# A change to a kernel

A Trainium2 kernel in raw Bass. Each change is traced through the code before it is run; then its result is given, and at the end why.

## The inputs

The reference program's inputs, by name, type and shape:

~~~text
L0_attn_x: float32 [2, 2048, 256]
L0_attn_w_attn: float32 [256, 768]
L0_attn_w_proj: float32 [256, 256]
L0_attn_lambda_q1: float32 [8]
L0_attn_lambda_q2: float32 [8]
L0_attn_lambda_k1: float32 [8]
L0_attn_lambda_k2: float32 [8]
L0_attn_gamma: float32 [16]
L0_ffn_gate_w: float32 [8, 256]
L0_ffn_beta: float32 [8]
L0_ffn_gate_proj_w: float32 [8, 256, 512]
L0_ffn_up_proj_w: float32 [8, 256, 512]
L0_ffn_down_proj_w: float32 [8, 512, 256]
L0_ffn_shared_gate_w: float32 [1, 256, 512]
L0_ffn_shared_up_w: float32 [1, 256, 512]
L0_ffn_shared_down_w: float32 [1, 512, 256]
L1_attn_in_proj_w: float32 [1024, 256]
L1_attn_conv_w: float32 [512, 1, 4]
L1_attn_conv_b: float32 [512]
L1_attn_x_proj_w: float32 [48, 512]
L1_attn_dt_proj_w: float32 [512, 16]
L1_attn_dt_proj_b: float32 [512]
L1_attn_A_log: float32 [512, 16]
L1_attn_D_skip: float32 [512]
L1_attn_out_proj_w: float32 [256, 512]
L1_ffn_k0: bool [512, 1024]
L1_ffn_k1: bool [1024, 1024]
L1_ffn_k2: bool [1024, 256]
L1_ffn_s0: float32 []
L1_ffn_s1: float32 []
L1_ffn_s2: float32 []
~~~

## The kernel

This version passes the check below. Parts that the changes do not touch are left out, as marked.

~~~python
import numpy as np
import concourse.bass as bass
from concourse import mybir
from contextlib import ExitStack
F32 = mybir.dt.float32
BF16 = mybir.dt.bfloat16
F16 = mybir.dt.float16
U32 = mybir.dt.uint32
U8 = mybir.dt.uint8
ACT = mybir.ActivationFunctionType
ALU = mybir.AluOpType
AX = mybir.AxisListType
P = 128
BATCH, T, D = 2, 2048, 256
N = BATCH * T
BLK = 512
NBLK = N // BLK
BPB = T // BLK
TPB = BLK // P
NT = N // P
KD = D // P
HEADS, HD = 16, 8
VD = 2 * HD
E, M = 8, 512
NE = E + 1
EPS = 1e-5
CREDIT = 1
LAMBDA_INIT = 0.2
# ... lines 29 to 35 stand in the diff
CT = DI // P
NS = 16
NTAP = 4
RANK = 16
F1 = 1024
I32 = mybir.dt.int32
REG = N + P
# ... lines 43 to 45 left out
TT = NT + RT
def credited(ctx, nc, sems, name):
    sems.append(ctx.enter_context(nc.semaphore(name)))
    return sems[-1]
class Chain:
    def __init__(self, eng, sem, per_turn=0):
        self.eng, self.sem, self.per, self.n, self.base = eng, sem, per_turn, 0, 0
    def turn(self, base):
        self.base, self.n = base, 0
    def mark(self, ins):
        ins.then_inc(self.sem, 1)
        self.n += 1
    def wait(self):
        self.eng.wait_ge(self.sem, self.base + self.n + CREDIT)
    def after(self, ins):
        self.mark(ins)
        self.wait()
    def end(self):
        assert self.n == self.per, (self.n, self.per)
def phase_norm_qkv(nc, io, keep, dram):
    with ExitStack() as ctx:
        sb = lambda name, shape, dt=F32: ctx.enter_context(nc.sbuf_tensor(name, shape, dt))
        ps = lambda name, shape, dt=F32: ctx.enter_context(nc.psum_tensor(name, shape, dt))
        sems = []
        sem = lambda name: credited(ctx, nc, sems, name)
# ... lines 71 to 79 left out
        region = sb("region", [P, E])
        before = sb("before", [P, P])
# ... lines 82 to 92 left out
        parts = sb("parts", [P, 2, 3, BLK], BF16)
# ... lines 94 to 105 left out
        count = sb("count", [P, E])
# ... lines 107 to 121 left out
        psV = ps("psV", [P, TPB, D])
# ... lines 123 to 145 left out
        parts_out = [sem(f"a_parts_out{s}") for s in range(2)]
# ... lines 147 to 150 left out
        dchain = sem("a_dchain")
        pchain = sem("a_pchain")
        iota_ready = sem("a_iota_ready")
        block = ctx.enter_context(nc.Block())
        CH = 52
        @block.sync
        def _(sp):
# ... lines 158 to 161 left out
            sp.dma_start(beta[:], io["beta"].partition_broadcast(P)).then_inc(w_in, 16)
            x_blk = io["x"].rearrange("(n j p) d -> n p j d", p=P, j=TPB)
            sp.dma_start(x[:], x_blk[0]).then_inc(x_in, 16)
            def stores(b, q):
                blk = b * BPB + q
# ... lines 167 to 179 stand in the diff
                    sp.wait_ge(x_free, blk + 1 + CREDIT)
                    sp.dma_start(dram["rows"][bass.ds(blk * BLK + E * REG, BLK), :]
                                 .rearrange("(j p) d -> p j d", p=P), xn[:]).then_inc(xn_out, 16)
                    sp.dma_start(x[:], io["x"][bass.ds((blk + 1) % NBLK * BLK, BLK), :]
                                 .rearrange("(j p) d -> p j d", p=P)).then_inc(x_in, 16)
# ... lines 185 to 191 stand in the diff
                row = sp.value_load(tail[0:1, e:e + 1], min_val=e * REG, max_val=e * REG + N)
                sp.dma_start(dram["rows"][bass.ds(row, P), :], zeros[:]).then_inc(tail_out, 16)
            sp.wait_ge(tail_out, 16 * E + CREDIT)
        @block.gpsimd
        def _(pool):
            c = Chain(pool, pchain)
            c.after(pool.memset(keep["ident"][:], 0.0))
            c.after(pool.affine_select(out=keep["ident"][:], in_=keep["ident"][:], compare_op=ALU.not_equal, fill=1.0,
                                       base=0, pattern=[[-1, P]], channel_multiplier=1))
            c.mark(pool.iota(iota_u[:, 0:E], pattern=[[1, E]], base=0, channel_multiplier=0))
# ... lines 202 to 209 left out
            pool.affine_select(out=before[:], in_=before[:], compare_op=ALU.is_gt, fill=0.0, base=0,
                               pattern=[[1, P]], channel_multiplier=-1).then_inc(consts, 1)
# ... lines 212 to 221 left out
        def _(dve):
# ... lines 223 to 227 left out
            with dve.Fori(0, NBLK) as blk:
# ... lines 229 to 265 left out
                c.mark(dve.tensor_copy(keep["hot"][:, bass.ds(blk, 1)].rearrange("p o k j e -> p (o k j e)"),
# ... lines 267 to 270 left out
                    if j < TPB - 1:
                        c.after(ins)
                ins.then_inc(both_ready, 1)
# ... lines 274 to 280 stand in the diff
                    c.after(dve.tensor_tensor(rest[:, 1], rest[:, 0], parts[:, s, 1], ALU.subtract))
                    dve.tensor_copy(parts[:, s, 2], rest[:, 1]).then_inc(parts_ready[s], 1)
                cut(0)
                dve.wait_ge(ranked, blk + 1 + CREDIT)
                c.after(dve.tensor_tensor(place[:], psK[:], region[:].unsqueeze(1).to_broadcast([P, TPB, E]), ALU.add))
                for w, src in enumerate((place, sig)):
                    c.mark(dve.tensor_tensor(pick[:, w].rearrange("p k j e -> p k (j e)"),
                                             hot[:].rearrange("p k j e -> p k (j e)"),
                                             src[:].rearrange("p j e -> p (j e)").unsqueeze(1)
# ... lines 290 to 346 left out
        def _(act):
# ... lines 348 to 357 left out
            with act.Fori(0, BATCH) as b:
                with act.Fori(0, BPB) as q:
# ... lines 360 to 378 left out
                    act.copy(keep["v"][:, b, :, bass.ds(q * TPB, TPB), :].rearrange("p h j d -> p j h d"),
                             psV[:].rearrange("p j (h d) -> p j h d", h=HEADS)).then_inc(v_free, 1)
        @block.tensor
        def _(pe):
# ... lines 383 to 427 left out
def phase_experts(nc, io, keep, dram):
    with ExitStack() as ctx:
        sb = lambda name, shape, dt=F32: ctx.enter_context(nc.sbuf_tensor(name, shape, dt))
        ps = lambda name, shape, dt=F32: ctx.enter_context(nc.psum_tensor(name, shape, dt))
        sems = []
        sem = lambda name: credited(ctx, nc, sems, name)
# ... lines 434 to 462 left out
        def known(i, lo, hi=TT):
            return not isinstance(i, int) or lo <= i < hi
        def at(table, i):
# ... lines 466 to 469 left out
        def _(sp):
            for s in sems:
                sp.sem_inc(s, CREDIT)
            def load(i, s):
                row = sp.value_load(at(keep["table"][0:1, 1], i), min_val=0, max_val=E * REG + N - P)
                if known(i, 2):
                    sp.wait_ge(x_turned, i - 1 + CREDIT)
                sp.dma_start(x[:, s], dram["rows"][bass.ds(row, P), :]).then_inc(x_in[s], 16)
            def store(i, s):
                sp.wait_ge(y_ready, i + 1 + CREDIT)
                rows = slice(i * P, (i + 1) * P) if isinstance(i, int) else bass.ds(i * P, P)
                sp.dma_start(dram["y"][rows, :], y[:, s]).then_inc(y_out[s], 16)
# ... lines 482 to 490 left out
        def _(act):
# ... lines 492 to 505 left out
        def _(dve):
# ... lines 507 to 524 left out
        def _(pe):
# ... lines 526 to 563 left out
def score_steps():
    out = []
    for c in range(BPB):
        for st in range(TPB * c + TPB):
            r = st - TPB * c
# ... lines 569 to 612 stand in the diff
        o2 = sb("o2", [P, ST_T, VD])
        lam_in = sb("lam_in", [P, 4, HD])
        lam_w = sb("lam_w", [P, 2, HD])
        lam_s = sb("lam_s", [P, 2])
# ... lines 617 to 769 stand in the diff
            dve.wait_ge(lam_load, 64 + CREDIT)
            lv = lam_in[:].rearrange("p (m w) d -> p m w d", w=2)
            lc.after(dve.tensor_tensor(lam_w[:], lv[:, :, 0], lv[:, :, 1], ALU.mult))
            lc.after(dve.tensor_reduce(lam_s[:], lam_w[:], AX.X, ALU.add))
            dve.wait_ge(lam_exp, 1 + CREDIT)
            lc.after(dve.tensor_tensor(lam[:, 0:1], lam_e[:, 0:1], lam_e[:, 1:2], ALU.subtract))
            dve.tensor_scalar(lam[:, 1:2], lam[:, 0:1], LAMBDA_INIT, None, ALU.add).then_inc(lam_ready, 1)
            for u in range(2):
                lc.mark(dve.memset(vaug[u][:, :, VD + 1:VW], 0.0))
                ins = dve.memset(vaug[u][:, :, VD:VD + 1], 1.0)
# ... lines 780 to 934 stand in the diff
        ps = lambda name, shape, dt=F32: ctx.enter_context(nc.psum_tensor(name, shape, dt))
        sems = []
        sem = lambda name: credited(ctx, nc, sems, name)
# ... lines 938 to 940 left out
        sq = sb("sq", [P, HEADS, TPB, VD])
        ss = sb("ss", [P, HEADS, TPB])
        var = sb("var", [P, HEADS, TPB])
# ... lines 944 to 950 left out
        index = sb("index", [P, 2, TPB], I32)
# ... lines 952 to 993 left out
        def _(sp):
# ... lines 995 to 997 left out
            for g in range(P // VD):
                sp.dma_start(gamma[g * VD:(g + 1) * VD, :], io["gamma"].unsqueeze(1)).then_inc(w_in, 16)
            with sp.Fori(0, NBLK) as blk:
                rows = lambda t: t[bass.ds(blk * BLK, BLK), :].rearrange("(j p) d -> p j d", p=P)
                sp.wait_ge(xf_ready, blk + CREDIT)
                sp.dma_start(x[:], rows(io["x"])).then_inc(in_x, 16)
                sp.dma_start(f[:], rows(dram["y"])).then_inc(in_x, 16)
                sp.wait_ge(x1_ready, blk + 1 + CREDIT)
                sp.dma_start(rows(dram["x1"]), x1[:]).then_inc(x1_out, 16)
# ... lines 1007 to 1009 left out
        def _(pool):
            pool.memset(pcarry[:], 0.0).then_inc(pool_set, 1)
            pool.wait_ge(pool_set, 1 + CREDIT)
            with pool.Fori(0, NBLK) as blk:
                pool.wait_ge(index_ready, blk + 1 + CREDIT)
                pool.tensor_tensor(pcarry[:, 0:1], pcarry[:, 0:1], pcarry[:, 0:1], ALU.mult)
                for k in range(2):
                    for j in range(TPB):
                        pool.indirect_dma_start(routed[:, k, j, :], None, dram["y"],
                                                bass.IndirectOffsetOnAxis(index[:, k, j:j + 1], 0)).then_inc(gathered, 16)
# ... lines 1020 to 1025 left out
        def _(act):
# ... lines 1027 to 1051 left out
        def _(dve):
            CH = 22
            dve.wait_ge(w_in, 16 * (1 + P // VD) + CREDIT)
# ... lines 1055 to 1060 left out
            SQ, CH = 3, 19
# ... lines 1062 to 1067 left out
            def head_squares(n):
# ... lines 1069 to 1073 left out
                dve.tensor_scalar(var[:], ss[:], 1.0 / VD, EPS, ALU.mult, ALU.add).then_inc(var_ready, 1)
# ... lines 1075 to 1149 left out
def phase_state_space(nc, io, keep, dram, out):
    with ExitStack() as ctx:
        sb = lambda name, shape, dt=F32: ctx.enter_context(nc.sbuf_tensor(name, shape, dt))
        ps = lambda name, shape, dt=F32: ctx.enter_context(nc.psum_tensor(name, shape, dt))
        sems = []
        sem = lambda name: credited(ctx, nc, sems, name)
# ... lines 1156 to 1158 left out
        UNITS = NS * CT
# ... lines 1160 to 1217 left out
        weights = sem("d_weights")
# ... lines 1219 to 1259 left out
        INPUTS = [("xz", e) for e in range(ET)] + [("xd", 0)] + [("dt", c) for c in range(CT)]
# ... lines 1261 to 1294 left out
        ITEMS = [(0, kind, e) for kind, e in INPUTS]
        for blk in range(NBLK):
# ... lines 1297 to 1302 left out
        PLACE = {item: (n % 2, n // 2 + 1) for n, item in enumerate(ITEMS)}
# ... lines 1304 to 1352 left out
            def freed(nb, kind, e):
                s, n = PLACE[(nb, kind, e)]
                sp.wait_ge(free[s], n + CREDIT)
# ... lines 1356 to 1523 left out
        def _(dve):
# ... lines 1525 to 1546 left out
            def cut_x(nb, k):
                dve.wait_ge(xh_ready, nb + 1 + CREDIT)
                dve.tensor_tensor(xl[:, k], xT[:, k], xh[:, k], ALU.subtract).then_inc(xl_ready, 1)
# ... lines 1550 to 1565 left out
            def cut_bc(nb, step):
                v, R = nb % 2, 2 * NS
                s = PLACE[(nb, "xd", 0)][0]
                if step == 0:
# ... lines 1570 to 1575 left out
                    dve.tensor_tensor(bc_rest[:], psW[s][0:R, :], bc[0:R, v], ALU.subtract).then_inc(bc_cut, 1)
# ... lines 1577 to 1580 left out
                if step == 2:
                    dve.wait_ge(xchain, 3 * nb + 2 + CREDIT)
                    dve.tensor_tensor(bc_rest[:], bc_rest[:], bc_mid[:], ALU.subtract).then_inc(xchain, 1)
# ... lines 1584 to 1607 left out
            def add_skip(nb, c):
                dve.wait_ge(y_added, UNITS * nb + SEG * (c // PAIR + 1) + CREDIT)
                dve.scalar_tensor_tensor(out=xs[:, nb % 2, c], in0=xs[:, nb % 2, c], scalar=vec[:, 2, c:c + 1],
                                         in1=psY[c % PAIR][:], op0=ALU.mult, op1=ALU.add).then_inc(yg_ready, 1)
            def low_part(nb, kind, f):
# ... lines 1613 to 1615 left out
                dve.scalar_tensor_tensor(out=lo[:, f], in0=psW[s][:], scalar=0.0, in1=hi[:, f],
                                         op0=ALU.max, op1=ALU.subtract).then_inc(free[s], 1)
# ... lines 1618 to 1685 left out
        def _(pe):
            pe.wait_ge(weights, 16 * LOADS + CREDIT)
# ... lines 1688 to 1719 left out
            def freed(nb, kind, e):
                s, n = PLACE[(nb, kind, e)]
                pe.wait_ge(free[s], n + CREDIT)
            def input_products(nb, kind, e, lo, hi):
                s, dst = place(nb, kind, e, lo == 0)
# ... lines 1725 to 1740 left out
            def sign_products(nb, kind, f, lo, hi):
                s, dst = place(nb, kind, f, lo == 0)
# ... lines 1743 to 1766 left out
            def out_products(nb, j, lo, hi):
                s, dst = place(nb, "out", j, lo == 0)
# ... lines 1769 to 1789 left out
            def add_state(g):
# ... lines 1791 to 1794 left out
                pe.matmul(psY[c % PAIR][:], ident[:], hc[:, g % CR], start=(s == 0), stop=(s == NS - 1),
                          skip_group_check=True).then_inc(y_added, 1)
# ... lines 1797 to 1815 left out
def build(nc, io, out):
    with ExitStack() as ctx:
        scratch = lambda name, shape, dt=F32: nc.dram_tensor(name, shape, dt, kind="Internal").ap()
        dram = {
# ... lines 1820 to 1826 stand in the diff
        sb = lambda c, name, shape, dt=F32: c.enter_context(nc.sbuf_tensor(name, shape, dt))
        keep = {
            "ident": sb(ctx, "ident", [P, P]),
            "moe_w": ctx.enter_context(nc.semaphore("moe_w")),
        }
        with ExitStack() as attn:
            keep["c"] = sb(attn, "c_all", [P, NBLK, 2 * TPB])
            keep["yslot"] = sb(attn, "yslot_all", [P, NBLK, 2 * TPB], I32)
            keep["v"] = sb(attn, "v_all", [P, BATCH, HEADS, ST_T, VD])
# ... lines 1836 to 1876 left out
~~~

## The check

Each version is built for the chip and then run in the instruction-level simulator with its race detector on. The run must end, and the outputs must be finite and agree with the reference within bounds. A version can fail by a data race, a semaphore race, a deadlock, NaN or inf, wrong values, a read of memory that it has not written, or a refusal by the build. The simulator fills memory that was never written with NaN and refuses most reads of bytes that still belong to an earlier tile. The race detector takes semaphore waits and drains, with what follows from them, as order. Queue order serves between TensorE's matmuls and transposes, except in the row-tile case below; on another engine it does not order a compute instruction's write after an earlier compute instruction's read, whatever the distance. It also counts as data races, when nothing orders them, two engines on one PSUM bank and 32-partition quadrant, reads included; two matmuls from different row tiles of one tiling mode into one bank and quadrant; and two Pool instructions in which different Q7 cores both read or both write the same 16 partitions, the cores being counted from each operand's start partition. A wait on an engine's compute instruction covers its earlier compute instructions. Most reads of SBUF or PSUM bytes last written under another tensor's name are refused, padding included.

## Change 1, to the kernel above

~~~diff
--- before.py
+++ after.py
@@ -29,7 +29,6 @@
 NEG = -1e30
 ST_T = T // P
 NH = BATCH * HEADS
-KQ = 9 * HD
 VW = 32
 OC = VD + 1
 DI = 512
@@ -167,13 +166,10 @@
                 for f in range(4):
                     sp.wait_ge(parts_ready[f % 2], 2 * blk + f // 2 + 1 + CREDIT)
                     maps = slice(f % 2 * HEADS, (f % 2 + 1) * HEADS)
-                    if f < 2:
-                        for x in range(3):
-                            sp.dma_start(dram["q"][b, maps, x, :, bass.ds(q * BLK, BLK)], parts[:, f % 2, x])\
-                              .then_inc(parts_out[f % 2], 16)
-                    else:
-                        sp.dma_start(dram["k"][b, maps, :, :, bass.ds(q * BLK, BLK)]
-                                     .rearrange("n d x t -> (n d) x t"), parts[:, f % 2]).then_inc(parts_out[f % 2], 16)
+                    rows = dram["q" if f < 2 else "k"]
+                    for x in range(3):
+                        sp.dma_start(rows[b, maps, x, :, bass.ds(q * BLK, BLK)], parts[:, f % 2, x])\
+                          .then_inc(parts_out[f % 2], 16)
             with sp.Fori(0, BATCH) as b:
                 with sp.Fori(0, BPB) as q:
                     blk = b * BPB + q
@@ -185,7 +181,7 @@
                     stores(b, q)
             sp.wait_ge(x_in, 16 * NBLK + 16 + CREDIT)
             for s in range(2):
-                sp.wait_ge(parts_out[s], 64 * NBLK + CREDIT)
+                sp.wait_ge(parts_out[s], 96 * NBLK + CREDIT)
             sp.wait_ge(xn_out, 16 * NBLK + CREDIT)
             sp.wait_ge(tail_ready, 1 + CREDIT)
             for e in range(E):
@@ -274,7 +270,7 @@
                 def cut(f):
                     s = f % 2
                     dve.wait_ge(qf_ready[s], 2 * blk + f // 2 + 1 + CREDIT)
-                    dve.wait_ge(parts_out[s], 64 * blk + f // 2 * 48 + CREDIT)
+                    dve.wait_ge(parts_out[s], 96 * blk + f // 2 * 48 + CREDIT)
                     c.after(dve.tensor_copy(parts[:, s, 0], qf[:, s]))
                     c.after(dve.tensor_tensor(rest[:, 0], qf[:, s], parts[:, s, 0], ALU.subtract))
                     c.after(dve.tensor_copy(parts[:, s, 1], rest[:, 0]))
@@ -569,44 +565,46 @@
             first = c == 0 and st == 1
             out.append((c, st, 0 if r < 0 or first else P * r, first))
     return out
-def max_units():
+def max_items():
     return [(a, i, ch, min(BLK, P * (i + 1) - BLK * ch))
-            for a in range(2) for i in range(ST_T) for ch in range(i // TPB + 1)]
+            for i in range(ST_T) for ch in range(i // TPB + 1) for a in range(2)]
 def phase_attention(nc, io, keep, dram):
     with ExitStack() as ctx:
         sb = lambda name, shape, dt=F32: ctx.enter_context(nc.sbuf_tensor(name, shape, dt))
         ps = lambda name, shape, dt=F32: ctx.enter_context(nc.psum_tensor(name, shape, dt))
         sems = []
         sem = lambda name: credited(ctx, nc, sems, name)
-        STEPS, UNITS = score_steps(), max_units()
-        NSTEP, NUNIT = len(STEPS), len(UNITS)
+        STEPS, ITEMS = score_steps(), max_items()
+        NSTEP, NITEM = len(STEPS), len(ITEMS)
+        TOTAL = NH * NSTEP
         BUFS = 8
-        SLOTS = 4
-        assert NSTEP % BUFS == 0 and BUFS == 2 * SLOTS
+        RING = 4
+        BANKS = 3
+        LAG = 4
+        FOLD = LAG + 3
+        POST = FOLD + 3
+        TURN = 2
+        AHEAD = 0.26
+        END = TOTAL + POST + 1
         LAST = [max(k for k, s in enumerate(STEPS) if s[0] == c) for c in range(BPB)]
-        FIRST_U, LAST_U = 1, 36
-        RING_CUTS = ((1, 2), (0, 1))
-        ISSUE = 400
-        LAG = 6
-        EVAC = LAG + 1
-        K_MAX, MROW = 96, 96
-        RING_HEAD = NUNIT + 1 + BPB
-        kslabs = sb("kslabs", [P, 2, 2, T], BF16)
-        qslabs = sb("qslabs", [P, 2, 2, T], BF16)
-        kslab = [[kslabs[:, u, a] for a in range(2)] for u in range(2)]
-        qslab = [[qslabs[:, u, a] for a in range(2)] for u in range(2)]
+        DIAG = [k for k, (c, st, off, first) in enumerate(STEPS) if st >= TPB * c]
+        HALF = P // 2
+        KM = 6 * HD
+        KS = KM + 3
+        kslab = [sb(f"kslab{u}", [P, T], BF16) for u in range(RING)]
+        qslab = [sb(f"qslab{u}", [P, T], BF16) for u in range(RING)]
         vaug = [sb(f"vaug{u}", [P, ST_T, VW]) for u in range(2)]
         prob = [sb(f"prob{s}", [P, 2, BLK]) for s in range(BUFS)]
-        pmax = sb("pmax", [P, 2 * ST_T, BPB])
+        pmax = sb("pmax", [P, 2, ST_T, BPB])
         nmax = sb("nmax", [P, 2 * ST_T])
+        mT = sb("mT", [2 * ST_T, P])
         mrest = sb("mrest", [2 * ST_T, 2, P])
         mpart = sb("mpart", [2 * ST_T, 3, P], BF16)
         ident_b = sb("ident_b", [P, P], BF16)
         mask_q = sb("mask_q", [P, P], BF16)
-        mask_k = sb("mask_k", [P, 2 * P], BF16)
         fold = sb("fold", [P, 2, OC])
         ov = [sb(f"ov{s}", [P, BLK]) for s in range(2)]
-        o = sb("o_head", [P, ST_T, 2, OC])
+        o = sb("o_head", [P, 2, ST_T, 2, OC])
         rs = sb("rs", [P, ST_T, 2])
         rl = sb("rl", [P, ST_T])
         o1 = sb("o1", [P, ST_T, VD])
@@ -617,153 +615,220 @@
         lam_e = sb("lam_e", [P, 2])
         lam = sb("lam", [P, 2])
         psS = [ps(f"psS{s}", [P, 2, BLK]) for s in range(2)]
-        psR = [ps(f"psR{s}", [P, BLK]) for s in range(2)]
-        psV = [ps(f"psVo{s}", [P, BLK]) for s in range(2)]
+        psR = [ps(f"psR{s}", [P, BLK]) for s in range(BANKS)]
+        psV = ps("psVo", [P, BLK])
         lam_load = sem("b_lam_load")
         lam_step = sem("b_lam_step")
         lam_exp = sem("b_lam_exp")
         lam_ready = sem("b_lam_ready")
         masks = sem("b_masks")
-        slab_in = [[sem(f"b_slab_in{u}{a}") for a in range(2)] for u in range(2)]
+        ones_ready = sem("b_ones_ready")
+        setup = sem("b_setup")
+        slab_in = [sem(f"b_slab_in{u}") for u in range(RING)]
         mrow_in = sem("b_mrow_in")
         scores_done = sem("b_scores_done")
-        prob_ready = [sem(f"b_prob_ready{s}") for s in range(SLOTS)]
-        pv_done = [sem(f"b_pv_done{s}") for s in range(SLOTS)]
-        ov_ready = [sem(f"b_ov_ready{s}") for s in range(2)]
+        prob_ready = sem("b_prob_ready")
+        prob_masked = sem("b_prob_masked")
+        pv_done = sem("b_pv_done")
+        ov_ready = sem("b_ov_ready")
         ring_full = sem("b_ring_full")
-        ring_free = sem("b_ring_free")
+        ring_free = [sem(f"b_ring_free{s}") for s in range(BANKS)]
         nmax_ready = sem("b_nmax_ready")
+        mchain = sem("b_mchain")
         mpart_ready = sem("b_mpart_ready")
-        dchain = sem("b_dchain")
+        rs_chain = sem("b_rs_chain")
         rs_ready = sem("b_rs_ready")
         pchain = sem("b_pchain")
-        setup = sem("b_setup")
         v_ready = sem("b_v_ready")
         post_done = sem("b_post_done")
         block = ctx.enter_context(nc.Block())
-        q_rows = dram["q"].rearrange("b n x d t -> (b n) (x d) t")
-        k_rows = dram["k"].rearrange("b n d x t -> (b n) (d x) t")
-        def spread_units():
-            spans = [2 * (BLK - off) + ISSUE if FIRST_U <= k <= LAST_U else 0 for k, (c, st, off, w) in enumerate(STEPS)]
-            costs = [w + ISSUE // 2 for a, i, ch, w in UNITS]
-            per_step, done, k = [[] for _ in range(NSTEP + 1)], 0, 0
-            for unit, cost in zip(UNITS, costs):
-                middle = (done + cost / 2) * sum(spans) / sum(costs)
-                while sum(spans[:k + 1]) < middle:
+        q_rows = dram["q"].rearrange("b n x d t -> (b n) x d t")
+        k_rows = dram["k"].rearrange("b n x d t -> (b n) x d t")
+        v_rows = keep["v"][:].rearrange("p b h s d -> p (b h) s d")
+        o_rows = keep["o"]
+        def place_items():
+            spans = [2 * (BLK - off) + 110 for c, st, off, first in STEPS]
+            costs = [w + 100 for a, i, ch, w in ITEMS]
+            late, early, done = [[] for _ in STEPS], [[] for _ in STEPS], 0
+            for x, cost in enumerate(costs):
+                at = (done + cost / 2) / sum(costs) - AHEAD
+                done += cost
+                k, where = 0, (at if at >= 0 else at + 1) * sum(spans)
+                while sum(spans[:k + 1]) < where:
                     k += 1
-                per_step[k].append(unit)
-                done += cost
-            return per_step
-        UNITS_AT = spread_units()
-        def ring_at(k, more):
-            out = [("max", n) for n in UNITS_AT[k]] if more else []
-            out += [("fold", c) for c in range(BPB) if LAST[c] + EVAC + 1 == k or (k == NSTEP and c == BPB - 1)]
-            if more and k == LAST_U + 2:
-                out.append(("turn", None))
-            return out
-        def ring_base(n):
-            return NUNIT + 1 + RING_HEAD * n
-        def heads(eng, turn):
-            with eng.Fori(0, NH // 2 - 1) as j:
-                for u in range(2):
-                    turn(2 * j + u, u, True)
-            turn(NH - 2, 0, True)
-            turn(NH - 1, 1, False)
+                (late if at >= 0 else early)[k].append(x)
+            return late, early
+        LATE, EARLY = place_items()
+        K_TURN = max(k for k in range(NSTEP) if LATE[k]) + TURN
+        assert K_TURN < NSTEP - TURN
+        START = [("max", 0, x) for x in range(NITEM)] + [("turn", 0, 0)]
+        START += [("max", 1, x) for k in range(NSTEP) for x in EARLY[k]]
+        def fills_at(g):
+            n, k = g // NSTEP, g % NSTEP
+            got = []
+            if n + 1 < NH:
+                got += [("max", n + 1, x) for x in LATE[k]]
+            if n + 2 < NH:
+                got += [("max", n + 2, x) for x in EARLY[k]]
+            if n + 1 < NH and k == K_TURN:
+                got.append(("turn", n + 1, 0))
+            for m in (n - 1, n):
+                for c in range(BPB):
+                    if 0 <= m < NH and NSTEP * m + LAST[c] + FOLD == g:
+                        got.append(("fold", m, c))
+            return got
+        FILLS = [fills_at(g) for g in range(END)]
+        PLACE = {fill: at for at, fill in enumerate(START + [x for fills in FILLS for x in fills])}
+        def freed(eng, fill):
+            at = PLACE[fill]
+            eng.wait_ge(ring_free[at % BANKS], at // BANKS + 1 + CREDIT)
+        def pairs_at(g):
+            got = []
+            for p in ((g - 1 - LAG) // 2, (g - 2 - LAG) // 2):
+                if 0 <= p < TOTAL // 2:
+                    opens = STEPS[2 * p % NSTEP][1] == 0 and p > 0
+                    if 2 * p + 1 + LAG + opens == g and p not in got:
+                        got.append(p)
+            return sorted(got)
+        def sums_at(g, lag):
+            return [(m, c) for m in (g // NSTEP - 1, g // NSTEP) for c in range(BPB)
+                    if 0 <= m < NH and NSTEP * m + LAST[c] + lag == g]
         @block.sync
         def _(sp):
             for s in sems:
                 sp.sem_inc(s, CREDIT)
             for w, name in enumerate(("lq1", "lk1", "lq2", "lk2")):
                 sp.dma_start(lam_in[:, w, :], io[name].partition_broadcast(P)).then_inc(lam_load, 16)
-            sp.wait_ge(setup, 2 + CREDIT)
-            def load(n, u):
+            sp.wait_ge(ones_ready, 2 * RING + CREDIT)
+            def load(n):
+                u = n % RING
+                if n >= RING:
+                    sp.wait_ge(scores_done, NSTEP * (n - RING + 1) + CREDIT)
                 for a in range(2):
-                    row = slice(2 * n + a, 2 * n + a + 1) if isinstance(n, int) else bass.ds(n * 2 + a, 1)
-                    sp.dma_start(qslab[u][a][0:KQ, :], q_rows[row].rearrange("o r t -> (o r) t").unsqueeze(1)
-                                 .to_broadcast([3 * HD, 3, T])).then_inc(slab_in[u][a], 16)
-                    sp.dma_start(kslab[u][a][0:KQ, :], k_rows[row].rearrange("o r t -> (o r) t")
-                                 .partition_broadcast(3)).then_inc(slab_in[u][a], 16)
-            def maxima(n, u):
+                    row, lo = 2 * n + a, HALF * a
+                    sp.dma_start(qslab[u][lo:lo + 3 * HD, :], q_rows[row, 0].unsqueeze(0).to_broadcast([3, HD, T]))\
+                      .then_inc(slab_in[u], 16)
+                    sp.dma_start(qslab[u][lo + 3 * HD:lo + 5 * HD, :], q_rows[row, 1].unsqueeze(0).to_broadcast([2, HD, T]))\
+                      .then_inc(slab_in[u], 16)
+                    sp.dma_start(qslab[u][lo + 5 * HD:lo + 6 * HD, :], q_rows[row, 2]).then_inc(slab_in[u], 16)
+                    for at, count in ((0, 3), (3, 2), (5, 1)):
+                        sp.dma_start(kslab[u][lo + at * HD:lo + (at + count) * HD, :],
+                                     k_rows[row, 0:count].rearrange("x d t -> (x d) t")).then_inc(slab_in[u], 16)
+            def maxima(n):
                 sp.wait_ge(mpart_ready, n + 1 + CREDIT)
                 for a in range(2):
                     for x in range(3):
-                        sp.dma_start(qslab[u][a][MROW + x:MROW + x + 1, :].rearrange("o (i t) -> o i t", t=P),
+                        row = HALF * a + KM + x
+                        sp.dma_start(qslab[n % RING][row:row + 1, :].rearrange("o (i t) -> o i t", t=P),
                                      mpart[a * ST_T:(a + 1) * ST_T, x, :]).then_inc(mrow_in, 16)
-            load(0, 0)
-            maxima(0, 0)
-            def turn(n, u, more):
-                if more:
-                    sp.wait_ge(scores_done, NSTEP * n + CREDIT)
-                    load(n + 1, 1 - u)
-                    maxima(n + 1, 1 - u)
-            heads(sp, turn)
+            load(0)
+            load(1)
+            maxima(0)
+            for n in range(2, NH):
+                load(n)
+                maxima(n - 1)
+            maxima(NH - 1)
         @block.gpsimd
         def _(pool):
             c = Chain(pool, masks)
-            c.after(pool.memset(kslabs[MROW:P], 1.0))
+            for u in range(RING):
+                for a in range(2):
+                    pool.memset(kslab[u][HALF * a + 32:HALF * a + HALF, :], 1.0).then_inc(ones_ready, 1)
+            pool.wait_ge(ones_ready, 2 * RING + CREDIT)
             c.mark(pool.memset(ident_b[:], 0.0))
             c.mark(pool.memset(mask_q[:], 0.0))
-            c.mark(pool.memset(mask_k[:, 0:P], NEG))
-            c.mark(pool.memset(mask_k[:, P:2 * P], 0.0))
             c.mark(pool.memset(fold[:], 0.0))
             c.wait()
             c.mark(pool.affine_select(out=ident_b[:], in_=ident_b[:], compare_op=ALU.not_equal, fill=1.0, base=0,
                                       pattern=[[-1, P]], channel_multiplier=1))
             c.mark(pool.affine_select(out=mask_q[:], in_=mask_q[:], compare_op=ALU.is_ge, fill=NEG, base=0,
                                       pattern=[[-1, P]], channel_multiplier=1))
-            c.mark(pool.affine_select(out=mask_k[:, P:2 * P], in_=mask_k[:, P:2 * P], compare_op=ALU.is_ge, fill=NEG,
-                                      base=0, pattern=[[1, P]], channel_multiplier=-1))
             for odd in range(2):
                 c.after(pool.affine_select(out=fold[:], in_=fold[:], compare_op=ALU.not_equal, fill=1.0,
                                            base=-VW * odd, pattern=[[-2 * VW, 2], [-1, OC]], channel_multiplier=1))
             pool.wait_ge(setup, 1 + CREDIT)
-            def values(n, u):
-                pool.tensor_copy(vaug[u][:, :, 0:VD], v_rows[:, bass.ds(n, 1)].rearrange("p o s d -> p (o s) d"))\
-                    .then_inc(v_ready, 1)
-            v_rows = keep["v"][:].rearrange("p b h s d -> p (b h) s d")
-            values(0, 0)
-            pool.wait_ge(lam_ready, 1 + CREDIT)
-            def turn(n, u, more):
-                if more:
-                    for s in range(SLOTS):
-                        pool.wait_ge(pv_done[s], (NSTEP // SLOTS) * n + CREDIT)
-                    values(n + 1, 1 - u)
+            def values(n):
+                if n >= 2:
+                    pool.wait_ge(pv_done, NSTEP * (n - 1) + CREDIT)
+                pool.tensor_copy(vaug[n % 2][:, :, 0:VD], v_rows[:, n]).then_inc(v_ready, 1)
+            def cut_max(n):
+                freed(pool, ("turn", n, 0))
+                pool.wait_ge(mrow_in, 96 * n + CREDIT)
+                pool.tensor_copy(mpart[:, 0], mT[:]).then_inc(mchain, 1)
+                pool.wait_ge(mchain, 4 * n + 1 + CREDIT)
+                pool.tensor_tensor(mrest[:, 0], mT[:], mpart[:, 0], ALU.subtract).then_inc(mchain, 1)
+                pool.wait_ge(mchain, 4 * n + 2 + CREDIT)
+                pool.tensor_copy(mpart[:, 1], mrest[:, 0]).then_inc(mchain, 1)
+                pool.wait_ge(mchain, 4 * n + 3 + CREDIT)
+                pool.tensor_tensor(mrest[:, 1], mrest[:, 0], mpart[:, 1], ALU.subtract).then_inc(mchain, 1)
+                pool.wait_ge(mchain, 4 * n + 4 + CREDIT)
+                pool.tensor_copy(mpart[:, 2], mrest[:, 1]).then_inc(mpart_ready, 1)
+            def mask(n, k):
+                c, st, off, first = STEPS[k]
+                w = 2 * P if first else P
+                pool.wait_ge(prob_ready, NSTEP * n + k + 1 + CREDIT)
+                region = prob[k % BUFS][:, :, off:off + w]
+                pool.affine_select(out=region, in_=region, compare_op=ALU.is_ge, fill=0.0, base=BLK * c + off - P * st,
+                                   pattern=[[0, 2], [1, w]], channel_multiplier=-1).then_inc(prob_masked, 1)
+            def combine(n):
                 pool.wait_ge(rs_ready, n + 1 + CREDIT)
-                p = Chain(pool, pchain)
-                p.turn(2 * n)
                 pool.wait_ge(post_done, n + CREDIT)
-                p.mark(pool.tensor_tensor(o1[:], o[:, :, 0, 0:VD], rs[:, :, 0:1].to_broadcast([P, ST_T, VD]), ALU.mult))
-                p.after(pool.tensor_tensor(o2[:], o[:, :, 1, 0:VD], rl[:].unsqueeze(2).to_broadcast([P, ST_T, VD]),
-                                           ALU.mult))
-                pool.tensor_tensor(keep["o"][:, bass.ds(n, 1)].rearrange("p o s d -> p (o s) d"), o1[:], o2[:],
-                                   ALU.subtract).then_inc(post_done, 1)
-            heads(pool, turn)
+                pool.tensor_tensor(o1[:], o[:, n % 2, :, 0, 0:VD], rs[:, :, 0:1].to_broadcast([P, ST_T, VD]), ALU.mult)\
+                    .then_inc(pchain, 1)
+                pool.tensor_tensor(o2[:], o[:, n % 2, :, 1, 0:VD], rl[:].unsqueeze(2).to_broadcast([P, ST_T, VD]),
+                                   ALU.mult).then_inc(pchain, 1)
+                pool.wait_ge(pchain, 2 * n + 2 + CREDIT)
+                pool.tensor_tensor(o_rows[:, n], o1[:], o2[:], ALU.subtract).then_inc(post_done, 1)
+            values(0)
+            cut_max(0)
+            values(1)
+            for g in range(END):
+                n, k = g // NSTEP, g % NSTEP
+                if n < NH and k in DIAG:
+                    mask(n, k)
+                if 1 <= n < NH - 1 and k == FOLD:
+                    values(n + 1)
+                if n + 1 < NH and k == K_TURN:
+                    cut_max(n + 1)
+                for m, c in sums_at(g, POST):
+                    if c == BPB - 1:
+                        combine(m)
         @block.scalar
         def _(act):
             act.wait_ge(lam_step, 2 + CREDIT)
             act.activation(lam_e[:], lam_s[:], ACT.Exp).then_inc(lam_exp, 1)
-            def turn(n, u, more):
-                for k in range(NSTEP):
-                    off, s = STEPS[k][2], k % SLOTS
-                    act.wait_ge(scores_done, NSTEP * n + k + 1 + CREDIT)
-                    act.wait_ge(pv_done[s], (NSTEP // SLOTS) * n + max(k // SLOTS - 1, 0) + CREDIT)
-                    act.activation(prob[k % BUFS][:, :, off:BLK], psS[k % 2][:, :, off:BLK], ACT.Exp)\
-                       .then_inc(prob_ready[s], 1)
-                    for c in range(BPB - 1):
-                        if LAST[c] + EVAC == k:
-                            copy_sum(n, c, more)
-                copy_sum(n, BPB - 1, more)
-            def copy_sum(n, c, more):
-                order = [x for k in range(NSTEP + 1) for x in ring_at(k, more)]
-                k = LAST[c]
-                for q in (k - 1, k):
-                    act.wait_ge(pv_done[q % SLOTS], (NSTEP // SLOTS) * n + q // SLOTS + 1 + CREDIT)
-                if c < 2:
-                    act.wait_ge(rs_ready, n + CREDIT)
-                else:
-                    act.wait_ge(ring_free, ring_base(n) + order.index(("fold", c - 2)) + 1 + CREDIT)
-                act.copy(ov[c % 2][:], psV[c % 2][:]).then_inc(ov_ready[c % 2], 1)
-            heads(act, turn)
+            def exponentials(g):
+                off = STEPS[g % NSTEP][2]
+                act.wait_ge(scores_done, g + 1 + CREDIT)
+                if g >= BUFS:
+                    act.wait_ge(pv_done, g - BUFS + 1 + CREDIT)
+                act.activation(prob[g % BUFS][:, :, off:BLK], psS[g % 2][:, :, off:BLK], ACT.Exp).then_inc(prob_ready, 1)
+            def copy_sum(n, c):
+                act.wait_ge(pv_done, NSTEP * n + LAST[c] + 1 + CREDIT)
+                act.copy(ov[c % 2][:], psV[:]).then_inc(ov_ready, 1)
+            def copy_fold(n, c):
+                at = PLACE[("fold", n, c)]
+                act.wait_ge(ring_full, at + 1 + CREDIT)
+                if n >= 2:
+                    act.wait_ge(post_done, n - 1 + CREDIT)
+                act.copy(o[:, n % 2, TPB * c:TPB * c + TPB].rearrange("p i a d -> p (i a d)"),
+                         psR[at % BANKS][:, 0:TPB * 2 * OC]).then_inc(ring_free[at % BANKS], 1)
+            def copy_max(n):
+                at = PLACE[("turn", n, 0)]
+                act.wait_ge(ring_full, at + 1 + CREDIT)
+                act.wait_ge(mpart_ready, n + CREDIT)
+                act.copy(mT[:], psR[at % BANKS][0:2 * ST_T, 0:P]).then_inc(ring_free[at % BANKS], 1)
+            copy_max(0)
+            for g in range(END):
+                if g < TOTAL:
+                    exponentials(g)
+                for kind, n, c in FILLS[g]:
+                    if kind == "fold":
+                        copy_fold(n, c)
+                    if kind == "turn":
+                        copy_max(n)
+                for n, c in sums_at(g, LAG + 1):
+                    copy_sum(n, c)
         @block.vector
         def _(dve):
             lc = Chain(dve, lam_step)
@@ -780,155 +845,114 @@
                 if u == 0:
                     lc.mark(ins)
             ins.then_inc(setup, 1)
-            lc.mark(dve.memset(kslabs[64:96].rearrange("p u a t -> p (u a t)").bitcast(F32), 0.0))
-            dve.memset(qslabs[64:P].rearrange("p u a t -> p (u a t)").bitcast(F32), 0.0).then_inc(setup, 1)
             lc.after(dve.memset(pmax[:], NEG))
-            dve.wait_ge(setup, 2 + CREDIT)
             dve.wait_ge(lam_ready, 1 + CREDIT)
-            CH = 4
-            class Ring:
-                base, n, slot0 = 0, 0, 0
-            def ring_bank():
-                dve.wait_ge(ring_full, Ring.base + Ring.n + 1 + CREDIT)
-                Ring.n += 1
-                return psR[(Ring.slot0 + Ring.n - 1) % 2]
-            def take_max(unit):
-                a, i, ch, w = unit
-                dve.tensor_reduce(pmax[:, a * ST_T + i, ch:ch + 1], ring_bank()[:, 0:w], AX.X, ALU.max)\
-                   .then_inc(ring_free, 1)
-            def whole_max():
-                dve.wait_ge(ring_free, Ring.base + Ring.n + CREDIT)
-                dve.tensor_reduce(nmax[:], pmax[:], AX.X, ALU.max, negate=True).then_inc(nmax_ready, 1)
-            def cut_max(n, c):
-                src = ring_bank()[0:2 * ST_T, 0:P]
-                dve.wait_ge(mrow_in, 96 * n + CREDIT)
-                c.after(dve.tensor_copy(mpart[:, 0], src))
-                dve.tensor_tensor(mrest[:, 0], src, mpart[:, 0], ALU.subtract).then_inc(ring_free, 1)
-                dve.wait_ge(ring_free, Ring.base + Ring.n + CREDIT)
-                c.after(dve.tensor_copy(mpart[:, 1], mrest[:, 0]))
-                c.after(dve.tensor_tensor(mrest[:, 1], mrest[:, 0], mpart[:, 1], ALU.subtract))
-                dve.tensor_copy(mpart[:, 2], mrest[:, 1]).then_inc(mpart_ready, 1)
-            c = Chain(dve, dchain)
-            for unit in UNITS:
-                take_max(unit)
-            whole_max()
-            cut_max(0, c)
-            def turn(n, u, more):
-                c = Chain(dve, dchain)
-                c.turn(3 + CH * n)
-                Ring.base, Ring.n, Ring.slot0 = ring_base(n), 0, (NUNIT + 1 + RING_HEAD * u) % 2
-                for k in range(NSTEP + 1):
-                    if k == FIRST_U and more:
-                        dve.wait_ge(nmax_ready, n + 1 + CREDIT)
-                    for kind, what in ring_at(k, more):
-                        if kind == "max":
-                            take_max(what)
-                        elif kind == "fold":
-                            dve.wait_ge(post_done, n + CREDIT)
-                            dve.tensor_copy(o[:, TPB * what:TPB * what + TPB].rearrange("p i a d -> p (i a d)"),
-                                            ring_bank()[:, 0:TPB * 2 * OC]).then_inc(ring_free, 1)
-                        else:
-                            cut_max(n + 1, c)
-                    if k == LAST_U and more:
-                        whole_max()
-                dve.wait_ge(ring_free, Ring.base + Ring.n + CREDIT)
-                c.after(dve.reciprocal(rs[:], o[:, :, :, VD]))
+            def take_max(n, x):
+                a, i, ch, w = ITEMS[x]
+                at = PLACE[("max", n, x)]
+                if x == 0 and n:
+                    dve.wait_ge(nmax_ready, n + CREDIT)
+                dve.wait_ge(ring_full, at + 1 + CREDIT)
+                dve.tensor_reduce(pmax[:, a, i, ch:ch + 1], psR[at % BANKS][:, 0:w], AX.X, ALU.max)                   .then_inc(ring_free[at % BANKS], 1)
+            def whole_max(n):
+                for x in range(NITEM - BANKS, NITEM):
+                    freed(dve, ("max", n, x))
+                if n:
+                    dve.wait_ge(mpart_ready, n + CREDIT)
+                dve.tensor_reduce(nmax[:], pmax[:].rearrange("p a i c -> p (a i) c"), AX.X, ALU.max, negate=True)\
+                   .then_inc(nmax_ready, 1)
+            def weights(n):
+                freed(dve, ("fold", n, BPB - 1))
+                dve.wait_ge(post_done, n + CREDIT)
+                dve.reciprocal(rs[:], o[:, n % 2, :, :, VD]).then_inc(rs_chain, 1)
+                dve.wait_ge(rs_chain, n + 1 + CREDIT)
                 dve.tensor_scalar(rl[:], rs[:, :, 1], lam[:, 1:2], None, ALU.mult).then_inc(rs_ready, 1)
-            heads(dve, turn)
+            def fills(got):
+                for kind, n, x in got:
+                    if kind == "max":
+                        take_max(n, x)
+                        if x == NITEM - 1:
+                            whole_max(n)
+            fills(START)
+            for g in range(END):
+                fills(FILLS[g])
+                for n, c in sums_at(g, POST):
+                    if c == BPB - 1:
+                        weights(n)
         @block.tensor
         def _(pe):
-            pe.wait_ge(masks, 11 + CREDIT)
-            pe.wait_ge(v_ready, 1 + CREDIT)
-            class Ring:
-                base, n, slot0 = 0, 0, 0
-            def take_slot():
-                ring = Ring.base + Ring.n
-                if not isinstance(ring, int) or ring >= 2:
-                    pe.wait_ge(ring_free, ring - 1 + CREDIT)
-                s = (Ring.slot0 + Ring.n) % 2
-                Ring.n += 1
-                return psR[s]
-            def max_unit(u, unit):
-                a, i, ch, w = unit
-                dst = take_slot()
-                diag = ch == i // TPB
-                ins = pe.matmul(dst[:, 0:w], qslab[u][a][0:K_MAX, i * P:(i + 1) * P],
-                                kslab[u][a][0:K_MAX, ch * BLK:ch * BLK + w], start=True, stop=True)
-                if diag:
-                    ins = pe.matmul(dst[:, w - P:w], ident_b[:], mask_q[:], start=False, stop=True,
-                                    skip_group_check=True)
+            pe.wait_ge(masks, 7 + CREDIT)
+            def take(fill):
+                at = PLACE[fill]
+                if at >= BANKS:
+                    pe.wait_ge(ring_free[at % BANKS], at // BANKS + CREDIT)
+                return psR[at % BANKS]
+            def max_products(n, x):
+                a, i, ch, w = ITEMS[x]
+                u, rows = n % RING, slice(HALF * a, HALF * a + KM)
+                dst = take(("max", n, x))
+                if x == 0:
+                    pe.wait_ge(slab_in[u], 192 * (n // RING + 1) + CREDIT)
+                ins = pe.matmul(dst[:, 0:w], qslab[u][rows, i * P:(i + 1) * P], kslab[u][rows, ch * BLK:ch * BLK + w],
+                                start=True, stop=True)
+                if ch == i // TPB:
+                    ins = pe.matmul(dst[:, w - P:w], ident_b[:], mask_q[:], start=False, stop=True, skip_group_check=True)
                 ins.then_inc(ring_full, 1)
             def turn_max(n):
                 pe.wait_ge(nmax_ready, n + 1 + CREDIT)
-                dst = take_slot()
+                dst = take(("turn", n, 0))
                 pe.transpose(dst[0:2 * ST_T, 0:P], nmax[:], keep["ident"][:]).then_inc(ring_full, 1)
-            for n, unit in enumerate(UNITS):
-                if n % (NUNIT // 2) == 0:
-                    pe.wait_ge(slab_in[0][unit[0]], 32 + CREDIT)
-                max_unit(0, unit)
-            turn_max(0)
-            def scores(n, u, k):
-                c, st, off, first = STEPS[k]
-                q = (k - 2) % SLOTS
-                pe.wait_ge(prob_ready[q], (NSTEP // SLOTS) * n + ((k - 2) // SLOTS + 1 if k >= 2 else 0) + CREDIT)
-                diag = st >= TPB * c
-                for a in range(2):
-                    ins = pe.matmul(psS[k % 2][:, a, off:BLK], kslab[u][a][:, st * P:(st + 1) * P],
-                                    qslab[u][a][:, c * BLK + off:(c + 1) * BLK], start=True, stop=True)
-                    if diag:
-                        lo = 0 if first else P
-                        ins = pe.matmul(psS[k % 2][:, a, off:off + 2 * P - lo], ident_b[:], mask_k[:, lo:2 * P],
-                                        start=False, stop=True, skip_group_check=True)
-                ins.then_inc(scores_done, 1)
-            def value_product(n, u, k):
-                c, st, off, _w = STEPS[k]
-                pe.wait_ge(prob_ready[k % SLOTS], (NSTEP // SLOTS) * n + k // SLOTS + 1 + CREDIT)
-                if st == 0:
-                    pe.wait_ge(ov_ready[c % 2], 2 * n + c // 2 + CREDIT)
-                for a in range(2):
-                    g = 2 * a + st % 2
-                    ins = pe.matmul(psV[c % 2][g * VW:(g + 1) * VW, off:BLK], vaug[u][:, st, :],
-                                    prob[k % BUFS][:, a, off:BLK], start=(st < 2), stop=(st >= TPB * c + TPB - 2),
-                                    skip_group_check=True)
-                ins.then_inc(pv_done[k % SLOTS], 1)
             def fold_sum(n, c):
-                pe.wait_ge(ov_ready[c % 2], 2 * n + c // 2 + 1 + CREDIT)
-                dst = take_slot()
+                pe.wait_ge(ov_ready, BPB * n + c + 1 + CREDIT)
+                dst = take(("fold", n, c))
                 for i in range(TPB):
                     ins = pe.matmul(dst[:, i * 2 * OC:(i + 1) * 2 * OC], ov[c % 2][:, i * P:(i + 1) * P],
                                     fold[:].rearrange("p a d -> p (a d)"), start=True, stop=True)
                 ins.then_inc(ring_full, 1)
-            def ring_work(n, u, ring):
-                for kind, what in ring:
+            def fills(got):
+                for kind, n, x in got:
                     if kind == "max":
-                        if UNITS.index(what) % (NUNIT // 2) == 0:
-                            pe.wait_ge(slab_in[1 - u][what[0]], loaded(n, u) + CREDIT)
-                        max_unit(1 - u, what)
+                        max_products(n, x)
                     elif kind == "fold":
-                        fold_sum(n, what)
+                        fold_sum(n, x)
                     else:
-                        turn_max(n + 1)
-            def turn(n, u, more):
-                Ring.base, Ring.n, Ring.slot0 = ring_base(n), 0, (NUNIT + 1 + RING_HEAD * u) % 2
-                pe.wait_ge(mrow_in, 96 * (n + 1) + CREDIT)
-                pe.wait_ge(v_ready, n + 1 + CREDIT)
-                for k in range(NSTEP):
-                    ring = ring_at(k, more)
-                    cuts = RING_CUTS[k % 2]
-                    ring_work(n, u, ring[:cuts[0]])
-                    scores(n, u, k)
-                    ring_work(n, u, ring[cuts[0]:cuts[1]])
-                    if k % 2 and k > LAG:
-                        value_product(n, u, k - LAG - 1)
-                        value_product(n, u, k - LAG)
-                    ring_work(n, u, ring[cuts[1]:])
-                for k in range(NSTEP - LAG, NSTEP):
-                    value_product(n, u, k)
-                for kind, what in ring_at(NSTEP, more):
-                    fold_sum(n, what)
-            def loaded(n, u):
-                return (n + 1 - (1 - u)) * 16 + 32
-            heads(pe, turn)
+                        turn_max(n)
+            def scores(g):
+                n, k = g // NSTEP, g % NSTEP
+                u = n % RING
+                c, st, off, first = STEPS[k]
+                if k == 0:
+                    pe.wait_ge(mrow_in, 96 * (n + 1) + CREDIT)
+                if g >= 2:
+                    pe.wait_ge(prob_ready, g - 1 + CREDIT)
+                for a in range(2):
+                    rows = slice(HALF * a, HALF * a + KS)
+                    ins = pe.matmul(psS[g % 2][:, a, off:BLK], kslab[u][rows, st * P:(st + 1) * P],
+                                    qslab[u][rows, c * BLK + off:(c + 1) * BLK], start=True, stop=True)
+                ins.then_inc(scores_done, 1)
+            def value_products(g):
+                n, k = g // NSTEP, g % NSTEP
+                c, st, off, first = STEPS[k]
+                pe.wait_ge(prob_ready, g + 1 + CREDIT)
+                if k in DIAG:
+                    pe.wait_ge(prob_masked, len(DIAG) * n + DIAG.index(k) + 1 + CREDIT)
+                if st == 0:
+                    pe.wait_ge(v_ready, n + 1 + CREDIT)
+                    pe.wait_ge(ov_ready, BPB * n + c + CREDIT)
+                for a in range(2):
+                    lo = (2 * a + st % 2) * VW
+                    ins = pe.matmul(psV[lo:lo + VW, off:BLK], vaug[n % 2][:, st, :], prob[g % BUFS][:, a, off:BLK],
+                                    start=(st < 2), stop=(st >= TPB * c + TPB - 2), skip_group_check=True)
+                ins.then_inc(pv_done, 1)
+            fills(START)
+            for g in range(END):
+                fills(FILLS[g][:1])
+                if g < TOTAL:
+                    scores(g)
+                fills(FILLS[g][1:])
+                for p in pairs_at(g):
+                    value_products(2 * p)
+                    value_products(2 * p + 1)
 def phase_project(nc, io, keep, dram):
     with ExitStack() as ctx:
         sb = lambda name, shape, dt=F32: ctx.enter_context(nc.sbuf_tensor(name, shape, dt))
@@ -1820,7 +1844,7 @@
             "rows": scratch("rows_d", [E * REG + N, D]),
             "y": scratch("y_d", [TT * P, D]),
             "q": scratch("q_d", [BATCH, 2 * HEADS, 3, HD, T], BF16),
-            "k": scratch("k_d", [BATCH, 2 * HEADS, HD, 3, T], BF16),
+            "k": scratch("k_d", [BATCH, 2 * HEADS, 3, HD, T], BF16),
             "x1": scratch("x1_d", [N, D]),
             "xn2T": scratch("xn2T_d", [KD, P, N]),
         }
~~~

### Trace

1. Hunks in order.
 - `KQ` is removed.
 - `stores` writes q and k with three DMAs each. `parts_out` goes to 96 per block, and `cut` and the final wait follow it.
 - `max_units` becomes `max_items`, with `a` innermost.
 - Buffers: four-slot `kslab`/`qslab`, new `mT`, doubled `o`, no `mask_k`. PSUM is `psS` 2x2 banks, `psR` 3, `psV` 1.
 - Semaphores: one each for `prob_ready`, `pv_done` and `ov_ready`; new `prob_masked`, `mchain`, `rs_chain`, `ones_ready`; `ring_free` per bank.
 - All five engine programs of the attention phase become static loops over `g`.
 - `k_d` becomes `[.., 3, HD, T]`.

2. Phase one. Each `f` posts 3*16 = 48, and slot `s` serves `f = s` and `s+2`, so it gets 96 per block. `cut` waits `96 * blk + f // 2 * 48`: all earlier stores for the first use, plus the first cut's 48 for the second. The end is 96*8. The k destination is now shaped like q's, 16x8x512 against 128x512. Closed.

3. Constants. NSTEP = 4+8+12+16 = 40, NH = 32, TOTAL = 1280, NITEM = 80, KM = 48, KS = 51, FOLD = 7, POST = 10, END = 1291. PSUM is 4+3+1 = 8 banks, which just fits. Slabs are 8 tensors of 4096 B = 32 KiB, equal to the old two pairs. `o` grows by 2176 B and `mT` adds 512 B, while `mask_k` gives back 512 B. The full total cannot be formed from what is printed; growth is small.

4. Are slab rows written before they are read? Pool sets kslab rows 32..63 and 96..127 to 1.0, 8 increments. SP waits `2 * RING + CREDIT` before it overwrites rows up to 47 and 64..111. Rows 48..50 keep ones. qslab rows 0..47 come from `load`, and 48..50 from `maxima`. Max products read 48 rows and scores 51, so rows 51..63 of qslab are never read. PE's wait on masks, after the memsets on Pool, covers the ones. Masks count 3+2+2 = 7, matching `pe.wait_ge(masks, 7 + CREDIT)`.

5. Is the split product right? q parts are laid 0,0,0,1,1,2 and k parts 0,1,2,0,1,0: six products of matching significance, none shifted. The max row is negated by `negate=True` and multiplies ones. Values hold.

6. Slab reuse. `load` makes 12 DMAs, 192, and PE waits `192 * (n // RING + 1)`. load(4) waits `scores_done` 40, so head 0 is finished; head 0's max products are earlier on PE. `maxima(3)` follows load(4) on SP, and head 3 starts only after heads 1 and 2, so SP is not circular. `slab_in` cannot be filled by a later load, since that load follows the scores of the slot's former head.

7. Row tiles. Operands at partitions 0 and 64 with K = 51 put `a=0` and `a=1` in different row tiles. Do two meet in one bank? `psS[g % 2][:, a, ...]` gives each `a` its own 2 KiB bank, and step g+2 returns with the same `a`. In the ring, bank `at % 3` may change `a`, but `take` waits `ring_free[at % BANKS]` at `at // BANKS`, the release of fill at-3. The diagonal add with `ident_b` uses K = 128, which is the whole array and not another row tile of the same mode; the Trainium skill says matmuls start and complete in program order. It is in the same bank, columns within w, start=False, so it accumulates.

8. Ring semaphores. ACT and DVE both increment `ring_free[s]`. Can the wrong one meet a wait? A bank has only one outstanding fill, since PE may not refill it before its release; increments on one bank are therefore chained. For at = 5: PE waits bank 2 at 1 (fill 2), and the reader then takes it to 2, which `freed` expects as 5//3+1. PE, DVE and ACT all follow START then FILLS, so `ring_full` is matched by `at + 1`.

9. Item placement. With AHEAD 0.26, early items of head n+2 lie in head n's tail and late items in head n+1. Where both fall in one k, late precedes early in the list. `take_max` at x = 0 waits `nmax_ready` n before overwriting `pmax`; `whole_max` waits its last releases, and a wait there covers earlier DVE instructions. It also waits `mpart_ready` n before writing `nmax`, which follows the former transpose through ACT and Pool.

10. Probability buffers. The exponential g waits `pv_done` g-7, which means product g-8 is done. For g = 8 that is product 0. Pool masks the diagonal in place after `prob_ready`; PE waits `prob_masked` at 16 per head before using it. At c=0, st=1, off=0, w=256 and base=-128: columns 0..127 become zero and the triangle is in 128..255. At st=15, c=3, off=384 and w=128. Coverage is right. Could an unmasked future score overflow exp? Only a difference near 88 would do it; the input scale is left out, so a small risk stays.

11. Value products. Pair 0 runs at g=5; pair 2 (st=0) at g=10 because of `opens`; pair 3 at g=11; the last at 1283, under END. `copy_sum(n,c)` comes at LAST+5, after the pair at LAST+4. The group opening at LAST+7 waits `ov_ready` `BPB * n + c`, so the single `psV` bank is not shared by ACT and PE. Steps st=0,1 start each quadrant at full width, so ACT reads no unwritten PSUM.

12. `ov[c % 2]` has lost its explicit free wait. Is the old fold still reading? For (n+1, 1), fold(n,3) is at local step 6, while `pv_done` for LAST 11 is issued at step 15. The wait on the later PE instruction covers the fold. Closed.

13. Max cut on Pool. `mchain` gets four per head, matching `4 * n + 1..4`. ACT overwrites `mT` only after `mpart_ready` n; Pool overwrites `mpart` only after `mrow_in` 96n. Head n+1's rows cannot be sent before that count, so PE's 96(n+1) cannot be met early.

14. Post work. fold(n,3) is at local step 6 of the next head; `weights` and `combine` at step 9. `copy_fold` waits `post_done` n-1 before reusing `o[:, n % 2]`, so head n-2 has been read. `weights` waits `post_done` n before `rs` and `rl` change; `pchain` is 2n+2. `values(n+1)` at step 7 waits `pv_done` 40n, whose last product is at step 3.

15. Could the engines block in a circle? At step 9 Pool masks, then waits for DVE `weights`; DVE needs PE only through that step, and PE first needs the mask of steps 8, 9 at step 13. At K_TURN, Pool waits ACT's copy, which follows ACT's exponential of that step and needs products only through six steps back, the diagonal ones already masked. PE's turn needs DVE's `whole_max`, whose waits lie earlier. No cycle. Tail: fold(31,3) at 1286 and weights at 1289, both inside END.

16. Set-up removal. `setup` now has one increment, and Pool waits 1. `lc.after(dve.memset(pmax...))` still waits the chain. The dropped qslab/kslab zeroing is not needed, as step 4 showed no read of rows 51..63.

17. Weighing. No fault was found. The riskiest new access is the pair of 64-row tiles feeding shared ring banks, closed by `pe.wait_ge(ring_free[at % BANKS], at // BANKS + CREDIT)`. Residual doubt lies with the full-array add behind a row-tiled product and with exp before masking. A pass is forecast.

Verdict before the run: it passes the check (chance of passing: 80 in 100).

### Result

The version passed the check. It also gave the right result on a Trainium2 chip.

## Why change 1 passed

A near version failed with a semaphore race:

~~~text
SemaphoreRace: DVE (I-8953) increments semaphore 164:b_ring_free from 82 to 83 and is not ordered after Pool (I-2579)'s wait for it >= 82, which can be met by Activation (I-4213) (incremented it to 82) and also by this update: on hardware the wait may pass after either.
~~~

From that version to this one (the hunks that bear on the fault; one other is left out):

~~~diff
--- before.py
+++ after.py
@@ -633,5 +633,5 @@
         ov_ready = sem("b_ov_ready")
         ring_full = sem("b_ring_full")
-        ring_free = sem("b_ring_free")
+        ring_free = [sem(f"b_ring_free{s}") for s in range(BANKS)]
         nmax_ready = sem("b_nmax_ready")
         mchain = sem("b_mchain")
@@ -680,4 +680,7 @@
         FILLS = [fills_at(g) for g in range(END)]
         PLACE = {fill: at for at, fill in enumerate(START + [x for fills in FILLS for x in fills])}
+        def freed(eng, fill):
+            at = PLACE[fill]
+            eng.wait_ge(ring_free[at % BANKS], at // BANKS + 1 + CREDIT)
         def pairs_at(g):
             got = []
@@ -750,5 +753,5 @@
                 pool.tensor_copy(vaug[n % 2][:, :, 0:VD], v_rows[:, n]).then_inc(v_ready, 1)
             def cut_max(n):
-                pool.wait_ge(ring_free, PLACE[("turn", n, 0)] + 1 + CREDIT)
+                freed(pool, ("turn", n, 0))
                 pool.wait_ge(mrow_in, 96 * n + CREDIT)
                 pool.tensor_copy(mpart[:, 0], mT[:]).then_inc(mchain, 1)
@@ -810,10 +813,10 @@
                     act.wait_ge(post_done, n - 1 + CREDIT)
                 act.copy(o[:, n % 2, TPB * c:TPB * c + TPB].rearrange("p i a d -> p (i a d)"),
-                         psR[at % BANKS][:, 0:TPB * 2 * OC]).then_inc(ring_free, 1)
+                         psR[at % BANKS][:, 0:TPB * 2 * OC]).then_inc(ring_free[at % BANKS], 1)
             def copy_max(n):
                 at = PLACE[("turn", n, 0)]
                 act.wait_ge(ring_full, at + 1 + CREDIT)
                 act.wait_ge(mpart_ready, n + CREDIT)
-                act.copy(mT[:], psR[at % BANKS][0:2 * ST_T, 0:P]).then_inc(ring_free, 1)
+                act.copy(mT[:], psR[at % BANKS][0:2 * ST_T, 0:P]).then_inc(ring_free[at % BANKS], 1)
             copy_max(0)
             for g in range(END):
@@ -851,7 +854,8 @@
                     dve.wait_ge(nmax_ready, n + CREDIT)
                 dve.wait_ge(ring_full, at + 1 + CREDIT)
-                dve.tensor_reduce(pmax[:, a, i, ch:ch + 1], psR[at % BANKS][:, 0:w], AX.X, ALU.max).then_inc(ring_free, 1)
+                dve.tensor_reduce(pmax[:, a, i, ch:ch + 1], psR[at % BANKS][:, 0:w], AX.X, ALU.max)                   .then_inc(ring_free[at % BANKS], 1)
             def whole_max(n):
-                dve.wait_ge(ring_free, PLACE[("max", n, NITEM - 1)] + 1 + CREDIT)
+                for x in range(NITEM - BANKS, NITEM):
+                    freed(dve, ("max", n, x))
                 if n:
                     dve.wait_ge(mpart_ready, n + CREDIT)
@@ -882,5 +886,5 @@
                 at = PLACE[fill]
                 if at >= BANKS:
-                    pe.wait_ge(ring_free, at - BANKS + 1 + CREDIT)
+                    pe.wait_ge(ring_free[at % BANKS], at // BANKS + CREDIT)
                 return psR[at % BANKS]
             def max_products(n, x):
~~~

The easiest place to break was the release count of the three ring banks, because Activation and DVE both increment it. The near version used one `ring_free`. `START` gives 80 max items and then the turn at place 80, so Pool's `PLACE[("turn", n, 0)] + 1 + CREDIT` is 82, the value in the message. Activation's `copy_max` was meant to supply the last increment. Likely the DVE update named is the release of the next max item, in another bank: nothing orders it after the Activation copy or after Pool's wait, so it could supply the 82nd count while `mT` was unwritten.

This version keeps `ring_free[at % BANKS]`. The turn is in bank 2 with threshold 80 // 3 + 1 + CREDIT = 28; the next fill, place 81, is in bank 0 and cannot touch that count. Within a bank, `pe.wait_ge(ring_free[at % BANKS], at // BANKS + CREDIT)` holds the refill until the previous release, and the reader waits `ring_full`, so increments of a bank form one chain. `whole_max` accordingly waits on the last three items. The deciding rule, that two unordered increments must not be able to meet one wait, comes from the message.

The trace in hindsight. Step 8 decided it: it asks whether the wrong engine's increment can meet a wait and closes that with one outstanding fill per bank. Its example, place 5 waiting 1 and leaving 2 (credit aside), recounts correctly.

Step 1 is false in "All five engine programs of the attention phase become static loops over `g`": four do, while sync uses `for n in range(2, NH)`. Nothing rests on it.

Step 12 tests only one reuse of `ov`; the pair (n, 0) to (n, 2) also closes, fold at step 10 against the product at step 27. The doubts left in step 17, the full-array add behind a row-tiled product and exp before masking, are settled for these inputs by the simulator and the chip run. Step 10's doubt rested on left-out input scales.

To carry over. When several engines release slots of one ring, check whether a later slot's release by another engine can supply the count a wait expects; one semaphore per bank, with refill waiting on that bank's last release, keeps the increments in a chain.
